# A change to a kernel

A Trainium2 kernel in raw Bass. Each change is traced through the code before it is run; then its result is given, and at the end why.

## The inputs

From the reference program:

~~~python
kernel_name = 'mk_lm_tower_d2_tok_ids768_r4_9f496f'
~~~

The reference program's inputs, by name, type and shape:

~~~text
x: int32 [4, 512]
L0_tok_tok_embed: float32 [50257, 768]
L0_tok_W1: float32 [192, 768]
L0_tok_b1: float32 [192]
L0_tok_W2: float32 [192, 192]
L0_tok_b2: float32 [192]
L0_attn_Wqkv: float32 [192, 576]
L0_attn_bqkv: float32 [576]
L0_attn_Wproj: float32 [192, 192]
L0_attn_bproj: float32 [192]
L0_attn_mean: float32 [192, 192]
L0_attn_logvar: float32 [192, 192]
L0_attn_mix_coef: float32 [192]
L0_ffn_ln1_w: float32 [192]
L0_ffn_ln1_b: float32 [192]
L0_ffn_ln2_w: float32 [192]
L0_ffn_ln2_b: float32 [192]
L0_ffn_attn_qkv_w: float32 [192, 576]
L0_ffn_attn_qkv_b: float32 [576]
L0_ffn_attn_proj_w: float32 [192, 192]
L0_ffn_attn_proj_b: float32 [192]
L0_ffn_w_g: float32 [192, 8]
L0_ffn_exp_fc_w: float32 [8, 192, 768]
L0_ffn_exp_fc_b: float32 [8, 1, 768]
L0_ffn_exp_proj_w: float32 [8, 768, 192]
L0_ffn_exp_proj_b: float32 [8, 1, 192]
L1_attn_Wq: float32 [192, 192]
L1_attn_bq: float32 [192]
L1_attn_Wk: float32 [192, 192]
L1_attn_bk: float32 [192]
L1_attn_Wv: float32 [192, 192]
L1_attn_bv: float32 [192]
L1_attn_Wo: float32 [192, 192]
L1_attn_bo: float32 [192]
L1_attn_lambda_q1: float32 [8]
L1_attn_lambda_k1: float32 [8]
L1_attn_lambda_q2: float32 [8]
L1_attn_lambda_k2: float32 [8]
L1_attn_subln_w: float32 [16]
L1_ffn_norm_scale: float32 [192]
L1_ffn_gate_w: float32 [16, 192]
L1_ffn_gate_b: float32 [16]
L1_ffn_mlp1_w: float32 [16, 768, 192]
L1_ffn_mlp1_b: float32 [16, 768]
L1_ffn_mlp2_w: float32 [16, 192, 384]
L1_ffn_mlp2_b: float32 [16, 192]
~~~

## The kernel

This version passes the check below. Parts that the changes do not touch are left out, as marked.

~~~python
from contextlib import ExitStack
import numpy as np
import concourse.bass as bass
from concourse import mybir
F32 = mybir.dt.float32
BF16 = mybir.dt.bfloat16
U32 = mybir.dt.uint32
I32 = mybir.dt.int32
ALU = mybir.AluOpType
ACT = mybir.ActivationFunctionType
AX = mybir.AxisListType
P = 128
B, S = 4, 512
N = B * S
NT = N // P
TPB = S // P
C = 192
HC = C // 2
# ... lines 19 to 23 left out
FRONT = 768
# ... lines 25 to 31 left out
def link(eng, sem, count, ins):
    count[0] += 1
    ins.then_inc(sem, 1)
    eng.wait_ge(sem, count[0])
class Slots:
# ... lines 37 to 43 left out
    def wait_ready(self, eng, n):
        eng.wait_ge(self.ready[n % self.size], n // self.size + 1)
def build_constants(nc, cx, sb, sem):
    k = {}
    par = k["par"] = {}
    for name in ("wq", "wk", "wv"):
        par[name] = sb("par_" + name, [HC, 2, C], F32)
    for name, shape in (("bq", [HC, 2]), ("bk", [HC, 2]), ("bkp", [P, 2]), ("bv", [P, C]), ("wo", [P, NC4, C]), ("bo", [P, C]),
                        ("gain", [P, C]), ("shift", [P, C]), ("subln", [P, 1]), ("neg_lambda", [P, 1])):
        par[name] = sb("par_" + name, shape, F32)
    k["ident"] = sb("ident", [P, P], F32)
    k["identb"] = sb("identb", [P, P], BF16)
    k["before"] = sb("before", [P, P], F32)
# ... lines 57 to 62 left out
    with nc.Block() as block:
        @block.gpsimd
        def _(pool):
            for name in ("wo", "subln"):
                nc.gpsimd.memset(par[name][:], 0.0)
            for name, value in (("ident", 0.0), ("identb", 0.0), ("before", 1.0), ("ones", 1.0), ("mask_qk", 0.0),
                                ("mask_kq", 0.0), ("sel_mean", 1.0 / HD)):
                last = nc.gpsimd.memset(k[name][:], value)
            last.then_inc(filled, 1)
# ... lines 72 to 87 left out
def embed(nc, k, sem, d, h, tab, neg_lambda, ahead):
    FK = FRONT // P
    RING = 2
    with ExitStack() as cx:
        def sb(name, shape, dt=F32):
            return cx.enter_context(nc.sbuf_tensor(name, shape, dt))
# ... lines 94 to 96 left out
        w1 = sb("w1", [P, FK, C])
        w2 = sb("w2", [HC, 2, C])
        b1 = sb("b1", [HC, 2])
        b2 = sb("b2", [P, C])
        rows = sb("rows", [P, RING * TPB, FRONT])
# ... lines 102 to 104 left out
        hid = ps("hid", [P, 2, S])
# ... lines 106 to 124 left out
        with nc.Block() as block:
            @block.sync
            def _(sp):
                sp.dma_start(ids[:], d["ids"]).then_inc(ids_in, 16)
                sp.dma_start(w1[:], d["tok_W1"]).then_inc(weights_in, 16)
                sp.dma_start(w2[:], d["tok_W2"]).then_inc(weights_in, 16)
                sp.dma_start(b1[:], d["tok_b1"]).then_inc(weights_in, 16)
# ... lines 132 to 185 left out
            def _(act_):
# ... lines 187 to 192 left out
                nc.scalar.activation(emix[:], mix[:], ACT.Exp, bias=neg_top[:], accum_out=esum[:]).then_inc(exp_ready, 1)
                nc.scalar.activation(tab[:, 0], logvar[:], ACT.Exp, scale=-0.5, bias=half_log2[:]).then_inc(scale_ready, 1)
# ... lines 195 to 207 left out
            def _(dve):
# ... lines 209 to 215 left out
                nc.vector.tensor_reduce(dots[:], prod[:], axis=AX.X, op=ALU.add).then_inc(dots_ready, 1)
# ... lines 217 to 253 left out
def normalise(nc, k, sem, tag, src, dst, dstT=None, gain=None, shift=None, inner=None, ahead=()):
    QT = NT // 4
    stats = k["stats"]
    with ExitStack() as cx:
        def sb(name, shape, dt=F32):
            return cx.enter_context(nc.sbuf_tensor(tag + name, shape, dt))
# ... lines 260 to 269 left out
        with nc.Block() as block:
# ... lines 271 to 276 left out
            def _(dve):
# ... lines 278 to 280 left out
                for t in range(NT):
                    last = nc.vector.bn_aggr(mv[:, t, :], stats[:, t, :])
# ... lines 283 to 290 left out
                for q in range(4):
                    tiles = range(q * QT, (q + 1) * QT)
                    out = inner if inner is not None else dst
                    for t in tiles:
                        if inner is None and gain is not None:
                            last = nc.vector.scalar_tensor_tensor(out=out[:, t, :], in0=src[:, t, :], scalar=mv[:, t, 0:1],
                                                                  in1=gain[:], op0=ALU.subtract, op1=ALU.mult)
                        else:
                            last = nc.vector.tensor_scalar(out[:, t, :], src[:, t, :], mv[:, t, 0:1], rstd[:, 0, t:t + 1],
                                                           ALU.subtract, ALU.mult)
                    if gain is None:
                        last.then_inc(quarter_ready, 1)
                        continue
                    do(last)
                    if inner is None:
                        for t in tiles:
                            last = nc.vector.scalar_tensor_tensor(out=dst[:, t, :], in0=dst[:, t, :], scalar=rstd[:, 0, t:t + 1],
                                                                  in1=shift[:], op0=ALU.mult, op1=ALU.add)
                        last.then_inc(quarter_ready, 1)
# ... lines 310 to 313 left out
                    for t in tiles:
                        last = nc.vector.scalar_tensor_tensor(out=dst[:, t, :], in0=inner[:, t, :], scalar=rstd[:, 1, t:t + 1],
                                                              in1=gain[:], op0=ALU.mult, op1=ALU.mult)
                    last.then_inc(quarter_ready if shift is None else scaled, 1)
# ... lines 318 to 326 left out
            def _(pe):
                for n in range(NT // 2 if dstT is not None else 0):
# ... lines 329 to 331 left out
                    for i in range(2):
                        for c in range(2):
                            at = (2 * c + i) * P
# ... lines 335 to 346 left out
def project_qkv(nc, k, sem, tag, xT, hd, q_pieces, k_pieces, vals, keys=None, guard=False, spill=(), spilled=None):
    with ExitStack() as cx:
        def sb(name, shape, dt=F32):
            return cx.enter_context(nc.sbuf_tensor(tag + name, shape, dt))
        wq, wk, wv, bq, bk, bkp, bv = (k["par"][x] for x in ("wq", "wk", "wv", "bq", "bk", "bkp", "bv"))
        R = 4
        x = sb("x", [HC, R, S])
        rest = sb("rest", [HC, R, S])
# ... lines 355 to 361 left out
        ones_set = sem(tag + "ones_set")
# ... lines 363 to 372 left out
        with nc.Block() as block:
            @block.sync
            def _(sp):
# ... lines 376 to 382 left out
                if spilled is not None:
                    h_words, h_home, vals_home = spill
                    sp.dma_start(h_home, h_words).then_inc(spilled, 16)
                    sp.wait_ge(ones_set, 2)
# ... lines 387 to 395 left out
            def _(pool):
                nc.gpsimd.memset(vals[:], 0.0).then_inc(ones_set, 1)
                pool.wait_ge(ones_set, 1)
                nc.gpsimd.memset(vals[:].rearrange("p t (h e) -> p (t h) e", e=VP)[:, :, HD:HD + 1], 1.0)\
                    .then_inc(ones_set, 1)
# ... lines 401 to 425 left out
            def _(dve):
# ... lines 427 to 431 left out
                for n, (what, c, b) in enumerate(items):
# ... lines 433 to 437 left out
                    if what == "v":
                        if c == 0:
                            dve.wait_ge(ones_set, 2)
# ... lines 441 to 463 left out
            def _(act):
                def whole(n):
# ... lines 466 to 469 left out
                    nc.scalar.activation(x[:, n % R, :], slot[n % 4][0:HC, :], ACT.Identity,
                                         bias=(bq if what == "q" else bk)[:, c:c + 1]).then_inc(ring.free[n % 4], 1)
                whole(0)
                for n in range(len(splits)):
# ... lines 474 to 479 left out
                    nc.scalar.activation(piece[1][:, r, :], rest[:, r, :], ACT.Copy).then_inc(mid_ready, 1)
def mixture_keys(nc, k, sem, tab, keys, k_pieces, row_buffers, h, vals, h_home, vals_home, spilled):
    G = 24
# ... lines 483 to 486 left out
    HALF = G // 2
    PAIRS_ALL = GROUPS * HALF
    OWN = 15
    RING = OWN + 4
# ... lines 491 to 498 left out
    with ExitStack() as cx:
        def sb(name, shape, dt=F32):
            return cx.enter_context(nc.sbuf_tensor("mk_" + name, shape, dt))
# ... lines 502 to 538 left out
        def wait_squared(eng, q, u):
            if by_pool(q):
                eng.wait_ge(squared_pool, pool_squares_before(q) + u + 1)
            else:
                eng.wait_ge(squared, 2 * q - pool_squares_before(q) + u + 1)
# ... lines 544 to 556 left out
        with nc.Block() as block:
            @block.scalar
            def _(act):
                def squares(q):
# ... lines 561 to 566 left out
                    for u in range(2):
                        nc.scalar.activation(pair(q)[:, u, :], keys[:, q // (C // 2), :], ACT.Square, scale=column(0, q, u),
                                             bias=column(1, q, u)).then_inc(squared, 1)
                def exps(q):
# ... lines 571 to 575 left out
                    for u in range(2):
                        nc.scalar.activation(pair(q)[:, u, :], pair(q)[:, u, :], ACT.Exp, scale=-1.0,
                                             bias=column(2, q, u)).then_inc(exped, 1)
# ... lines 579 to 599 left out
            def _(dve):
                def minimum(n, j):
# ... lines 602 to 605 left out
                    if n >= 2 and j == G - 1:
                        dve.wait_ge(dropped, n)
                        dve.wait_ge(off_pool, (n - 1) * (HALF - len(DVE_PAIRS)))
# ... lines 609 to 624 left out
                for n in range(GROUPS + 1):
                    if n:
                        dve.wait_ge(snapped, n)
                    for p in range(HALF):
# ... lines 629 to 633 left out
                        if n and p == SCALE_AT:
                            dve.wait_ge(alpha_ready, n)
                            dve.wait_ge(total_ready, n)
                            if n == 1:
                                dve.wait_ge(filled, 16 * sum(rows.shape[0] for rows in row_buffers) // (ZERO_TILES * P))
# ... lines 639 to 694 left out
                                mm = nc.tensor.matmul(total[n % 2][:, w:w + 512], k["ident"][:], pair(q)[:, u, w:w + 512],
                                                      start=p == 0 and u == 0, stop=False)
# ... lines 697 to 699 left out
                        mm = nc.tensor.matmul(total[n % 2][:, w:w + 512], k["ident"][:], scaled[:, w:w + 512],
                                              start=False, stop=True)
                    mm.then_inc(total_ready, 1)
            @block.sync
            def _(sp):
# ... lines 705 to 713 left out
                for ch in range(BLOCKS):
# ... lines 715 to 718 left out
                    for i in range(3):
                        rows = k_pieces.rearrange("b (p d) c (h s) -> p (d c h) b s", p=3, s=S)[i]
# ... lines 721 to 723 left out
                        else:
                            for b in range(0, B, 2):
                                part = piece[i][b * 32:b * 32 + 64, :]
                                sp.dma_start(rows[P:C, b:b + 2, :], part.rearrange("r (b s) -> r b s", s=S)).then_inc(stored, 16)
# ... lines 728 to 731 left out
def attend(nc, k, sem, tag, q_pieces, k_pieces, vals, yT, heads, scale, causal=False, sum_factor=1.0, neg_lambda=None,
# ... lines 733 to 742 left out
    R = 4
# ... lines 744 to 780 left out
    G = LAG + SLOTS * T + 10 + NORMS
# ... lines 782 to 792 left out
    with ExitStack() as cx:
        def sb(name, shape, dt=F32):
            return cx.enter_context(nc.sbuf_tensor(tag + name, shape, dt))
# ... lines 796 to 799 left out
        rest = sb("rest", [P, TPB, 4])
# ... lines 801 to 822 left out
        def wait_slot_free(eng, n):
            if n >= 2:
                eng.wait_ge(slot_free[n % 2], n // 2)
        def wait_slot_ready(eng, n):
            eng.wait_ge(slot_ready[n % 2], n // 2 + 1)
        def wait_slot_emptied(eng, n):
            eng.wait_ge(slot_free[n % 2], n // 2 + 1)
        with nc.Block() as block:
            @block.sync
            def _(sp):
# ... lines 833 to 845 left out
                for g in range(G):
                    if g and rows_at(g - 1) is not None:
                        t = rows_at(g - 1)
                        sp.wait_ge(taken, score_at["rows", t] + 1)
# ... lines 850 to 876 left out
            def _(pool):
# ... lines 878 to 886 left out
                for t in range(T + 4):
# ... lines 888 to 902 left out
                    if t < T:
                        for i in (SLOTS - 2, SLOTS - 1):
                            wait_slot_emptied(pool, ring["max", t * SLOTS + i])
                        if t:
                            pool.wait_ge(scored, score_at["rows", t - 1] + 1)
# ... lines 908 to 910 left out
                        nc.gpsimd.tensor_tensor(rest[:], top[:, t % 2], top_pieces[:, :, 0, :], ALU.subtract).then_inc(split, 1)
                        pool.wait_ge(split, base + 2)
                        nc.gpsimd.tensor_copy(top_pieces[:, :, 1, :], rest[:]).then_inc(split, 1)
# ... lines 914 to 1078 left out
def head_rms(nc, k, sem, yT, factor):
    items = [(c, b) for c in range(NC4) for b in range(B)]
    R = 4 * len(items)
    with ExitStack() as cx:
        def sb(name, shape, dt=F32):
            return cx.enter_context(nc.sbuf_tensor("hr_" + name, shape, dt))
# ... lines 1085 to 1097 left out
        with nc.Block() as block:
# ... lines 1099 to 1128 left out
            def _(pe):
                pe.wait_ge(selected, 2)
                last = len(items) - 1
                for n in range(len(items)):
                    pe.wait_ge(square_ready, n + 1)
                    nc.tensor.matmul(means[:], gather_sel[:, R - 4 - 4 * n:2 * R - 4 - 4 * n], square[:, n % 2, :],
                                     start=n == 0, stop=n == last).then_inc(gathered, 1)
# ... lines 1136 to 1141 left out
            def _(act):
                act.wait_ge(cleared, 1)
                act.wait_ge(gathered, len(items))
                nc.scalar.activation(root[:], means[:], ACT.Sqrt, bias=eps[0:R, :]).then_inc(root_ready, 1)
# ... lines 1146 to 1179 left out
def route(nc, k, sem, tag, d, x, xT, wg, bg, gate_in, E, K, capacity, tiles, x_rows, t, weight, comb):
    G = K if capacity else 1
# ... lines 1182 to 1184 left out
    with ExitStack() as cx:
        def sb(name, shape, dt=F32):
            return cx.enter_context(nc.sbuf_tensor(tag + name, shape, dt))
# ... lines 1188 to 1195 left out
        hot = sb("hot", [P, K, NT, E])
# ... lines 1197 to 1223 left out
        iotas, rows_kept = sem(tag + "iotas"), sem(tag + "rows_kept")
        logits_ready, chain, counted_ready, counts_ready, gap_ready, expo_ready = (sem(tag + x) for x in (
            "logits_ready", "chain", "counted_ready", "counts_ready", "gap_ready", "expo_ready"))
        with nc.Block() as block:
# ... lines 1228 to 1234 stand in the diff
                nc.gpsimd.iota(io_128[:], pattern=[[P, NT]], base=0, channel_multiplier=0,
                               allow_small_or_imprecise_dtypes=True)
                nc.gpsimd.iota(io_next[:], pattern=[[P, LIMITS]], base=P, channel_multiplier=0,
                               allow_small_or_imprecise_dtypes=True)
# ... lines 1239 to 1254 left out
                nc.tensor.matmul(acc_before[:, 0:G * NE], k["before"][:], cols, start=True, stop=True)
# ... lines 1256 to 1261 left out
            def _(dve):
# ... lines 1263 to 1276 left out
                for j in range(K):
                    do(V.tensor_reduce(best[:, j, :], logit[:], axis=AX.X, op=ALU.max))
# ... lines 1279 to 1281 left out
                    do(V.tensor_reduce(least[:], key[:], axis=AX.X, op=ALU.min))
                    do(V.tensor_tensor(hot[:, j], key[:], over_e(least[:]), ALU.is_equal))
                    if j < K - 1:
                        do(V.scalar_tensor_tensor(out=logit[:], in0=hot[:, j], scalar=-3e38, in1=logit[:],
                                                  op0=ALU.mult, op1=ALU.add))
                if capacity:
                    V.tensor_copy(counted[:], hot[:]).then_inc(counted_ready, 1)
                else:
                    do(V.tensor_tensor(same[:], hot[:, 0], hot[:, 1], ALU.add))
                    do(V.tensor_tensor(key[:], hot[:, 2], hot[:, 3], ALU.add))
                    V.tensor_tensor(counted[:, 0], same[:], key[:], ALU.add).then_inc(counted_ready, 1)
                for j in range(K):
                    last = V.tensor_tensor(gap[:, j], best[:, j], best[:, 0], ALU.subtract)
                last.then_inc(gap_ready, 1)
# ... lines 1296 to 1315 left out
                else:
                    count = a[:, 0, NT - 1, :].unsqueeze(2).to_broadcast([P, E, NT])
                    do(V.tensor_tensor(over[:], count, io_128[:].unsqueeze(1).to_broadcast([P, E, NT]), ALU.is_gt))
                    do(V.tensor_reduce(padded[:], over[:], axis=AX.X, op=ALU.add))
# ... lines 1320 to 1330 left out
                do(V.tensor_reduce(tile_f[:], past[:], axis=AX.X, op=ALU.add))
                do(V.tensor_scalar(tile_f[:], tile_f[:], float(E - 1), None, ALU.min))
                do(V.tensor_copy(tile_expert[:], tile_f[:]))
                for j in range(K):
                    g = j if capacity else 0
                    do(V.tensor_tensor(prod[:, j], hot[:, j], rank[:, g], ALU.mult))
                    do(V.tensor_tensor(prod2[:, j], hot[:, j], start[:].unsqueeze(1).to_broadcast(whole), ALU.mult))
                do(V.tensor_reduce(rank_k[:], prod[:], axis=AX.X, op=ALU.add))
                do(V.tensor_reduce(slot_k[:], prod2[:], axis=AX.X, op=ALU.add))
# ... lines 1340 to 1342 left out
                do(V.tensor_reduce(whole_k[:].rearrange("p k t -> p (k t)"), over_k[:], axis=AX.X, op=ALU.add))
# ... lines 1344 to 1355 left out
                do(V.tensor_tensor(comb[:], hot[:, 0], over_e(weight[:, 0]), ALU.mult))
                for j in range(1, K):
                    do(V.tensor_tensor(prod[:, j], hot[:, j], over_e(weight[:, j]), ALU.mult))
                    do(V.tensor_tensor(comb[:], comb[:], prod[:, j], ALU.add))
def list_tokens(nc, sem, tag, t, comb, x_rows, E, K, tiles):
    with ExitStack() as cx:
        def sb(name, shape, dt=F32):
            return cx.enter_context(nc.sbuf_tensor(tag + name, shape, dt))
# ... lines 1364 to 1367 left out
        part, token, get_f, absent, put_f = (sb(x, [P, tiles]) for x in ("part", "token", "get_f", "absent", "put_f"))
        listed = cx.enter_context(nc.psum_tensor(tag + "listed", [P, 2, 512], F32))
        tile_ready, part_ready, block_ready, used, chain, comb_kept = (sem(tag + x) for x in (
            "tile_ready", "part_ready", "block_ready", "used", "chain", "comb_kept"))
# ... lines 1372 to 1378 stand in the diff
                V = nc.vector
                for j in range(K):
                    r = j % 2
                    if j >= 2:
# ... lines 1383 to 1394 left out
                V.tensor_tensor(t["hot"][:], t["io_expert"][:].unsqueeze(1).to_broadcast([P, tiles, E]),
# ... lines 1396 to 1402 left out
                do(V.tensor_scalar(absent[:], token[:], 0.0, float(2 * N), ALU.is_equal, ALU.mult))
# ... lines 1404 to 1406 left out
            def _(act):
                for j in range(K):
# ... lines 1409 to 1412 left out
                    nc.scalar.activation(by_part[:, r], tile_hot[:, r], ACT.Identity, scale=t["from_one"][:]).then_inc(part_ready, 1)
            @block.tensor
            def _(pe):
                for j in range(K):
# ... lines 1417 to 1419 left out
                    for i in range(NT):
                        first, last = j == 0 and i == 0, j == K - 1 and i == NT - 1
                        nc.tensor.matmul(listed[:, 0, 0:tiles], row_hot[:, r, i, :], by_part[:, r, i, :], start=first, stop=last)
                        mm = nc.tensor.matmul(listed[:, 1, 0:tiles], row_hot[:, r, i, :], by_block[:, r, i, :], start=first, stop=last)
                    mm.then_inc(used, 1)
def experts(nc, k, sem, tag, d, E, F, A, swiglu, tiles, t, x_rows, sums, w2, weights_in):
    AC = A // P
    FH = F // 2
    LIMIT, ALPHA = 7.0, 1.702
    tile_expert = t["expert"]
    with ExitStack() as cx:
        def sb(name, shape, dt=F32):
            return cx.enter_context(nc.sbuf_tensor(tag + name, shape, dt))
# ... lines 1433 to 1444 stand in the diff
        gate = sb("gate", [P, 2, A]) if swiglu else None
        y = sb("y", [P, 2, C])
# ... lines 1447 to 1476 stand in the diff
                    for r in range(4):
                        load(4 * p + r, r)
            @block.gpsimd
            def _(pool):
                def gather(i):
                    if i >= 2:
                        pool.wait_ge(x_moved, i - 1)
                    pool.indirect_dma_start(out=xr[:, i % 2, :], out_offset=None, in_=x_rows,
                                            in_offset=bass.IndirectOffsetOnAxis(ap=t["get"][:, i:i + 1], axis=0))\
                        .then_inc(row_in[i % 2], 16)
                def scatter(i):
                    pool.wait_ge(y_moved, i + 1)
                    if i >= 2:
                        pool.wait_ge(sent[i % 2], 16 * (i // 2))
# ... lines 1491 to 1497 stand in the diff
                    if i + 4 < tiles:
                        gather(i + 4)
                    scatter(i)
                for par in range(2):
                    pool.wait_ge(sent[par], 16 * (tiles // 2))
            @block.tensor
            def _(pe):
                def turn_x(i, par, half):
# ... lines 1506 to 1526 stand in the diff
                    ge(pe, y_moved, i)
                    for c in range(AC):
                        mm = nc.tensor.matmul(y_ps[:, 0:C], act_sb[:, par, c * P:(c + 1) * P],
                                              w2_flat[:, bass.ds(e * (AC * C) + c * C, C)], start=c == 0, stop=c == AC - 1)
# ... lines 1531 to 1537 stand in the diff
                layer1(0, 0, 1)
                def body(i, r, turn, half):
                    par = r % 2
                    layer1(i, r, turn)
                    turn_x(i + 1, 1 - par, half)
                    layer2(i - 1, 1 - par, expert(i - 1))
                for i in range(1, 4):
                    body(i, i, 1, (i + 1) // 2)
                with pe.Fori(1, tiles // 4 - 1) as p:
                    for r in range(4):
                        body(4 * p + r, r, p + 1, 2 * p + (r + 1) // 2)
                for i in range(tiles - 4, tiles - 1):
                    body(i, i % 4, i // 4 + 1, (i + 1) // 2)
                last = tiles - 1
                layer1(last, 3, tiles // 4)
                layer2(last - 1, 0, expert(last - 1))
                layer2(last, 1, expert(last))
            @block.vector
            def _(dve):
# ... lines 1557 to 1577 stand in the diff
                                                   op0=ALU.add, op1=ALU.mult).then_inc(mix_ready, 1)
                    dve.wait_ge(mix_ready, i + 1)
                    dve.wait_ge(gate_ready, i + 1)
                    ge(dve, y_ready, i - 1)
                    nc.vector.tensor_tensor(act_sb[:, par, :], lin[:, par, :], gate[:, par, :], ALU.mult).then_inc(act_ready, 1)
# ... lines 1583 to 1606 stand in the diff
                    if not isinstance(half, int) or half > 0:
# ... lines 1608 to 1624 stand in the diff
    QUARTERS = 4
    TQ = NT // QUARTERS
    with ExitStack() as cx:
        def sb(name, shape, dt=F32):
            return cx.enter_context(nc.sbuf_tensor(tag + name, shape, dt))
# ... lines 1630 to 1639 left out
        with nc.Block() as block:
            @block.sync
            def _(sp):
                sp.dma_start(b2[:], d["b2"]).then_inc(b2_in, 16)
                for q in range(QUARTERS):
                    for i in range(2):
                        rows = sums[i][q * TQ * P:(q + 1) * TQ * P, :]
                        sp.dma_start(got[:, i, q * TQ:(q + 1) * TQ, :], rows.rearrange("(a p) c -> p a c", p=P))\
                            .then_inc(sums_in[q], 16)
            @block.tensor
            def _(pe):
                for q in range(QUARTERS):
                    for i in range(TQ):
                        mm = nc.tensor.transpose(turned_ps[0:E, q, i * P:(i + 1) * P], comb[:, q * TQ + i, :], k["ident"][:])
# ... lines 1654 to 1670 left out
            def _(pool):
                for q in range(QUARTERS):
                    part = slice(q * TQ, (q + 1) * TQ)
                    nc.gpsimd.tensor_tensor(base[:, part, :], first[:, part, :], second[:, part, :], ALU.add).then_inc(summed, 1)
            @block.vector
            def _(dve):
# ... lines 1677 to 1682 left out
                for q in range(QUARTERS):
                    part = slice(q * TQ, (q + 1) * TQ)
                    dve.wait_ge(sums_in[q], 32)
                    nc.vector.tensor_tensor(got[:, 0, part, :], got[:, 0, part, :], got[:, 1, part, :], ALU.add).then_inc(added, 1)
                for q in range(QUARTERS):
                    part = slice(q * TQ, (q + 1) * TQ)
# ... lines 1689 to 1691 left out
                        dve.wait_ge(combined, q)
                        for t in range((q - 1) * TQ, q * TQ):
                            nc.vector.bn_stats(k["stats"][:, t, :], out[:, t, :])
                dve.wait_ge(combined, QUARTERS)
# ... lines 1696 to 1702 stand in the diff
        weight = tables.sb(tag + "weight", [P, K, NT])
        comb = tables.sb(tag + "comb", [P, NT, E])
        w2 = tables.sb(tag + "w2", [P, E, A // P, C])
        weights_in = sem(tag + "weights_in")
        with scope() as tokens:
# ... lines 1708 to 1712 left out
            with scope() as turned:
                x = turned.sb(tag + "x", [P, NT, C])
                xT = turned.sb(tag + "xT", [HC, 2, N])
# ... lines 1716 to 1723 left out
                route(nc, k, sem, tag + "r_", d, x, xT, wg, bg, gate_in, E, K, capacity, tiles, x_rows, t, weight, comb)
            list_tokens(nc, sem, tag + "d_", t, comb, x_rows, E, K, tiles)
            experts(nc, k, sem, tag + "e_", d, E, F, A, swiglu, tiles, t, x_rows, sums, w2, weights_in)
        combine(nc, k, sem, tag + "c_", d, E, comb, sums, first, second, out)
# ... lines 1728 to 1734 left out
def tower(nc, d, out):
    with ExitStack() as cx:
        def sb(name, shape, dt=F32):
            return cx.enter_context(nc.sbuf_tensor(name, shape, dt))
        held = []
        def sem(name):
            held.append(nc.alloc_semaphore(name=name))
            return held[-1]
# ... lines 1743 to 1747 left out
        par = k["par"]
        h = sb("h", [P, NT, C])
        k["stats"] = sb("stats", [P, NT, 6])
        q_pieces, k_pieces = (nc.dram_tensor(n, (B, 3 * HD, NC4, 4 * S), BF16, kind="Internal").ap()
                              for n in ("q_pieces", "k_pieces"))
        q_pieces2 = nc.dram_tensor("q_pieces2", (B, 3 * HD // 2, NC4, 8 * S), BF16, kind="Internal").ap()
        k_pieces2 = nc.dram_tensor("k_pieces2", (B, 5 * HD // 2, NC4, 8 * S), BF16, kind="Internal").ap()
        tiles0, tiles1 = 8 * CAPACITY // P, 4 * NT + 16
        sums = [[nc.dram_tensor(f"m{m}_sums{i}", (N, C), F32, kind="Internal").ap() for i in range(2)] for m in range(2)]
# ... lines 1757 to 1791 left out
        def pre_norm_block():
            with scope() as ffn:
                x2 = ffn.sb("x2", [P, NT, C])
                with scope() as attn:
# ... lines 1796 to 1802 left out
                    attend(nc, k, sem, "a1_", q_pieces, k_pieces, vals, yT, NH, 1.0 / float(np.sqrt(HD)), causal=True,
                           ahead=output(d["ffn"]) + projection(d["diff"]) + affine(d["ffn"]["ln2_w"], d["ffn"]["ln2_b"]))
                    project_out(nc, k, sem, "o1_", yT, x1, x2)
                mixture_of_experts(nc, k, sem, "m0_", d["moe0"], scope,
                                   lambda x, xT, ahead: normalise(
                                       nc, k, sem, "n3_", x2, x, xT, par["gain"], par["shift"], ahead=ahead),
                                   E=8, K=2, F=4 * C, A=4 * C, swiglu=False, capacity=CAPACITY, tiles=tiles0, sums=sums[0],
# ... lines 1810 to 1824 left out
        def gated_experts():
            with scope() as moe:
                x = moe.sb("x4", [P, NT, C])
                mixture_of_experts(nc, k, sem, "m1_", d["moe1"], scope,
                                   lambda t, tT, ahead: normalise(nc, k, sem, "n6_", h, t, tT, par["gain"],
                                                                  inner=x, ahead=ahead),
                                   E=16, K=4, F=4 * C, A=2 * C, swiglu=True, capacity=None, tiles=tiles1, sums=sums[1],
# ... lines 1832 to 1840 left out
def kernel(**inputs):
    import concourse.bacc as _bacc
    from concourse.bass_utils import run_bass_kernel_spmd as _run
    a = {n: np.asarray(v) for n, v in inputs.items()}
    def halves(w):
        return w.reshape(2, HC, -1).transpose(1, 0, 2)
    def by_dim(heads):
        return np.arange(C).reshape(heads, C // heads).T.reshape(C)
    rows12, rows24 = by_dim(NH), by_dim(2 * NH)
    arrays = {}
    arrays["ids"] = a["x"].reshape(NT, P).T
    arrays["tok_embed"] = a["L0_tok_tok_embed"]
    arrays["tok_W1"] = a["L0_tok_W1"].T.reshape(FRONT // P, P, C).transpose(1, 0, 2)
    arrays["tok_W2"] = halves(a["L0_tok_W2"].T)
    arrays["tok_b1"] = a["L0_tok_b1"].reshape(2, HC).T
    arrays["tok_b2"] = a["L0_tok_b2"]
    w = a["L0_attn_Wqkv"].reshape(C, C, 3)
    bias = a["L0_attn_bqkv"].reshape(C, 3)
    for i, n in enumerate("qkv"):
        arrays[f"mix.W{n}"] = halves(w[:, :, i] if n == "v" else w[:, rows12, i])
    bq, bk = bias[rows12, 0], bias[rows12, 1]
    arrays["mix.bq"] = bq.reshape(2, HC).T
    arrays["mix.bk"] = bk.reshape(2, HC).T
    arrays["mix.bk_packed"] = np.stack([bk[0:P], np.concatenate([bk[P:C], bk[P:C]])], axis=1)
    arrays["mix.bv"] = bias[:, 2]
    arrays["mix.Wo"] = a["L0_attn_Wproj"]
    arrays["mix.bo"] = a["L0_attn_bproj"]
    arrays["mix_mean"] = a["L0_attn_mean"][rows12]
    arrays["mix_logvar"] = a["L0_attn_logvar"][rows12]
    arrays["mix_coef"] = a["L0_attn_mix_coef"]
    for g, p in (("ffn", "L0_ffn_"), ("diff", "L1_attn_")):
        for i, n in enumerate("qkv"):
# ... lines 1873 to 1876 left out
            if n != "v":
                rows = rows12 if g == "ffn" else rows24
                wn, bn = wn[:, rows], bn[rows]
            arrays[f"{g}.W{n}"] = halves(wn)
            arrays[f"{g}.b{n}"] = bn if n == "v" else bn.reshape(2, HC).T
    arrays["ffn.Wo"], arrays["ffn.bo"] = a["L0_ffn_attn_proj_w"], a["L0_ffn_attn_proj_b"]
    arrays["diff.Wo"], arrays["diff.bo"] = a["L1_attn_Wo"], a["L1_attn_bo"]
    for n in ("ln1_w", "ln1_b", "ln2_w", "ln2_b"):
# ... lines 1885 to 1907 stand in the diff
    nc = _bacc.Bacc("TRN2", target_bir_lowering=False, num_devices=1)
    d, feeds = {}, {}
    for n, v in arrays.items():
        name = "in_" + n.replace(".", "_")
        ap = nc.dram_tensor(name, v.shape, mybir.dt.from_np(v.dtype), kind="ExternalInput").ap()
# ... lines 1913 to 1918 left out
    out = nc.dram_tensor("out_0", (N, C), F32, kind="ExternalOutput").ap()
    tower(nc, d, out)
    r = _run(nc, [feeds], core_ids=[0])
    return r.results[0]["out_0"].reshape(B, S, C)
~~~

## The check

Each version is built for the chip and then run in the instruction-level simulator with its race detector on. The run must end, and the outputs must be finite and agree with the reference within bounds. A version can fail by a data race, a semaphore race, a deadlock, NaN or inf, wrong values, a read of memory that it has not written, or a refusal by the build. The simulator fills memory that was never written with NaN and refuses most reads of bytes that still belong to an earlier tile.

## Change 1, to the kernel above

~~~diff
--- before.py
+++ after.py
@@ -1228,7 +1228,8 @@
             @block.sync
             def _(sp):
                 sp.dma_start(x_rows[:, 0:C].rearrange("(a p) c -> p a c", p=P), x[:]).then_inc(rows_kept, 16)
-                sp.wait_ge(rows_kept, 16)
+                sp.dma_start(x_rows[:, C:2 * P].rearrange("(a p) c -> p a c", p=P), x[:, :, P:C]).then_inc(rows_kept, 16)
+                sp.wait_ge(rows_kept, 32)
             @block.gpsimd
             def _(pool):
                 nc.gpsimd.iota(io_e[:], pattern=[[1, E]], base=0, channel_multiplier=0, allow_small_or_imprecise_dtypes=True)
@@ -1372,7 +1373,7 @@
         with nc.Block() as block:
             @block.sync
             def _(sp):
-                sp.dma_start(x_rows[:, C:C + E].rearrange("(a p) e -> p a e", p=P), comb[:]).then_inc(comb_kept, 16)
+                sp.dma_start(x_rows[:, 2 * P:2 * P + E].rearrange("(a p) e -> p a e", p=P), comb[:]).then_inc(comb_kept, 16)
                 sp.wait_ge(comb_kept, 16)
             @block.vector
             def _(dve):
@@ -1433,12 +1434,13 @@
         def ps(name, shape, dt=F32):
             return cx.enter_context(nc.psum_tensor(tag + name, shape, dt))
         w2_flat = w2[:].rearrange("p e c f -> p (e c f)")
-        w1 = sb("w1", [HC + 1, 4, 2, F])
+        HALF = P // 2
+        w1 = sb("w1", [P, 4, F + FH + F // P])
         w1_in = [sem(f"{tag}w1_in{i}") for i in range(4)]
-        xr = sb("xr", [P, 2, C + E])
+        xr = sb("xr", [P, 2, 2 * P + E])
         picked = sb("picked", [P, 2, E])
         share = sb("share", [P, tiles])
-        xrT = sb("xrT", [HC + 1, 2, 2, P])
+        xrT = sb("xrT", [P, 2, 2, P])
         act_sb = sb("act_sb", [P, 2, A])
         glu = sb("glu", [P, 2, A]) if swiglu else None
         lin = sb("lin", [P, 2, A]) if swiglu else None
@@ -1447,30 +1449,35 @@
         xt_ps = ps("xt_ps", [P, 512])
         hid = [ps(f"hid{i}", [P, 2, 512]) for i in range(2)]
         y_ps = ps("y_ps", [P, 512])
-        ones_set, row_in = sem(tag + "ones_set"), [sem(f"{tag}row_in{i}") for i in range(2)]
+        row_in = [sem(f"{tag}row_in{i}") for i in range(2)]
         x_turned, x_moved, hid_ready, glu_ready, gate_ready, act_ready = (sem(tag + x) for x in (
             "x_turned", "x_moved", "hid_ready", "glu_ready", "gate_ready", "act_ready"))
         lin_ready, mix_ready, y_ready, y_moved, picked_ready, share_ready = (sem(tag + x) for x in (
             "lin_ready", "mix_ready", "y_ready", "y_moved", "picked_ready", "share_ready"))
+        lin_added = sem(tag + "lin_added")
         sent = [sem(f"{tag}sent{i}") for i in range(2)]
+        def bias(r, o, f):
+            at = F + FH + o * (FH // P) + f
+            return w1[:, r, at:at + 1]
         def ge(eng, s, value):
             if not isinstance(value, int) or value > 0:
                 eng.wait_ge(s, value)
         def steady(eng, body):
-            body(1, 1)
-            body(2, 0)
-            with eng.Fori(1, (tiles - 2) // 2) as p:
-                body(2 * p + 1, 1)
-                body(2 * p + 2, 0)
+            for i in range(1, 4):
+                body(i, i)
+            with eng.Fori(1, tiles // 4 - 1) as p:
+                for r in range(4):
+                    body(4 * p + r, r)
+            for i in range(tiles - 4, tiles - 1):
+                body(i, i % 4)
         with nc.Block() as block:
             @block.sync
             def _(sp):
                 def load(i, r):
                     if not isinstance(i, int) or i >= 4:
-                        sp.wait_ge(hid_ready, i - 3)
+                        sp.wait_ge(act_ready, i - 3)
                     e = sp.value_load(tile_expert[0:1, bass.ds(i, 1)], min_val=0, max_val=E - 1)
-                    sp.dma_start(w1[0:HC, r:r + 1, :, :], d["w1"][:, bass.ds(e, 1)]).then_inc(w1_in[r], 16)
-                    sp.dma_start(w1[HC:HC + 1, r:r + 1, 1, :], d["b1"][:, bass.ds(e, 1)]).then_inc(w1_in[r], 16)
+                    sp.dma_start(w1[:, r:r + 1, :], d["w1"][:, bass.ds(e, 1)]).then_inc(w1_in[r], 16)
                 for i in range(4):
                     load(i, i)
                 with sp.Fori(1, tiles // 4) as p:
@@ -1491,7 +1498,6 @@
                     pool.indirect_dma_start(out=sums[i % 2], out_offset=bass.IndirectOffsetOnAxis(ap=t["put"][:, i:i + 1], axis=0),
                                             in_=y[:, i % 2, :], in_offset=None, bounds_check=N - 1, oob_is_err=False,
                                             compute_op=ALU.add).then_inc(sent[i % 2], 16)
-                nc.gpsimd.memset(xrT[HC:HC + 1, :, :, :], 1.0).then_inc(ones_set, 1)
                 for i in range(4):
                     gather(i)
                 for i in range(tiles):
@@ -1506,21 +1512,22 @@
                     pe.wait_ge(row_in[par], 16 * (half + 1))
                     ge(pe, x_moved, i)
                     for c in range(2):
-                        mm = nc.tensor.transpose(xt_ps[0:HC, c * P:(c + 1) * P], xr[:, par, c * HC:(c + 1) * HC],
-                                                 k["ident"][:])
+                        mm = nc.tensor.transpose(xt_ps[:, c * P:(c + 1) * P], xr[:, par, c * P:(c + 1) * P], k["ident"][:])
                     mm.then_inc(x_turned, 1)
                 def layer1(i, r, turn):
                     par = r % 2
-                    pe.wait_ge(w1_in[r], 32 * turn)
+                    pe.wait_ge(w1_in[r], 16 * turn)
                     pe.wait_ge(x_moved, i + 1)
                     ge(pe, act_ready, i - 1)
                     for o in range(2):
                         for f in range(FH // P):
-                            for c in range(2):
-                                rows = HC + c
-                                mm = nc.tensor.matmul(hid[par][:, o, f * P:(f + 1) * P],
-                                                      w1[0:rows, r, c, o * FH + f * P:o * FH + (f + 1) * P],
-                                                      xrT[0:rows, par, c, :], start=c == 0, stop=c == 1)
+                            nc.tensor.matmul(hid[par][:, o, f * P:(f + 1) * P], w1[:, r, o * FH + f * P:o * FH + (f + 1) * P],
+                                             xrT[:, par, 0, :], start=f == 0, stop=False)
+                    for f in range(FH // P):
+                        for o in range(2):
+                            rows = slice(o * HALF, (o + 1) * HALF)
+                            mm = nc.tensor.matmul(hid[par][:, o, f * P:(f + 1) * P], w1[rows, r, F + f * P:F + (f + 1) * P],
+                                                  xrT[rows, par, 1, :], start=False, stop=f == FH // P - 1)
                     mm.then_inc(hid_ready, 1)
                 def layer2(i, par, e):
                     pe.wait_ge(act_ready, i + 1)
@@ -1531,7 +1538,6 @@
                     mm.then_inc(y_ready, 1)
                 def expert(i):
                     return pe.value_load(tile_expert[0:1, bass.ds(i, 1)], min_val=0, max_val=E - 1)
-                pe.wait_ge(ones_set, 1)
                 pe.wait_ge(weights_in, 16 * E)
                 turn_x(0, 0, 0)
                 turn_x(1, 1, 0)
@@ -1557,21 +1563,25 @@
                 def move_x(i, par):
                     dve.wait_ge(x_turned, i + 1)
                     ge(dve, hid_ready, i - 1)
-                    nc.vector.tensor_tensor(picked[:, par:par + 1, :], xr[:, par:par + 1, C:C + E], t["hot"][:, bass.ds(i, 1), :],
+                    nc.vector.tensor_tensor(picked[:, par:par + 1, :], xr[:, par:par + 1, 2 * P:2 * P + E], t["hot"][:, bass.ds(i, 1), :],
                                             ALU.mult).then_inc(picked_ready, 1)
-                    nc.vector.tensor_copy(xrT[0:HC, par, :, :], xt_ps[0:HC, 0:2 * P].rearrange("p (c t) -> p c t", c=2))\
+                    nc.vector.tensor_copy(xrT[:, par, :, :], xt_ps[:, 0:2 * P].rearrange("p (c t) -> p c t", c=2))\
                         .then_inc(x_moved, 1)
                     dve.wait_ge(picked_ready, i + 1)
                     nc.vector.tensor_reduce(share[:, bass.ds(i, 1)], picked[:, par, :], axis=AX.X, op=ALU.add)\
                         .then_inc(share_ready, 1)
-                def activate(i, par):
+                def activate(i, r):
                     if not swiglu:
                         return
+                    par = r % 2
                     dve.wait_ge(hid_ready, i + 1)
                     ge(dve, act_ready, i - 1)
-                    nc.vector.tensor_scalar(glu[:, par, :], hid[par][:, 0, 0:A], LIMIT, None, ALU.min).then_inc(glu_ready, 1)
-                    nc.vector.tensor_scalar(lin[:, par, :], hid[par][:, 1, 0:A], LIMIT, -LIMIT, ALU.min, ALU.max)\
-                        .then_inc(lin_ready, 1)
+                    for f in range(FH // P):
+                        last = nc.vector.tensor_scalar(glu[:, par, f * P:(f + 1) * P], hid[par][:, 0, f * P:(f + 1) * P],
+                                                       bias(r, 0, f), LIMIT, ALU.add, ALU.min)
+                    last.then_inc(glu_ready, 1)
+                    dve.wait_ge(lin_added, i + 1)
+                    nc.vector.tensor_scalar(lin[:, par, :], lin[:, par, :], LIMIT, -LIMIT, ALU.min, ALU.max).then_inc(lin_ready, 1)
                     dve.wait_ge(lin_ready, i + 1)
                     dve.wait_ge(glu_ready, i + 1)
                     nc.vector.scalar_tensor_tensor(out=lin[:, par, :], in0=lin[:, par, :], scalar=1.0, in1=glu[:, par, :],
@@ -1583,24 +1593,31 @@
                 move_x(0, 0)
                 move_x(1, 1)
                 activate(0, 0)
-                def body(i, par):
-                    move_x(i + 1, 1 - par)
-                    activate(i, par)
+                def body(i, r):
+                    move_x(i + 1, 1 - r % 2)
+                    activate(i, r)
                 steady(dve, body)
-                last = tiles - 1
-                activate(last, 1)
+                activate(tiles - 1, 3)
             @block.scalar
             def _(act):
-                def activate(i, par):
+                def activate(i, r):
+                    par = r % 2
+                    act.wait_ge(hid_ready, i + 1)
                     if swiglu:
+                        ge(act, act_ready, i - 1)
+                        for f in range(FH // P):
+                            last = nc.scalar.activation(lin[:, par, f * P:(f + 1) * P], hid[par][:, 1, f * P:(f + 1) * P],
+                                                        ACT.Identity, bias=bias(r, 1, f))
+                        last.then_inc(lin_added, 1)
                         act.wait_ge(glu_ready, i + 1)
-                        ge(act, act_ready, i - 1)
                         nc.scalar.activation(gate[:, par, :], glu[:, par, :], ACT.Sigmoid, scale=ALPHA).then_inc(gate_ready, 1)
                     else:
-                        act.wait_ge(hid_ready, i + 1)
                         ge(act, y_ready, i - 1)
-                        nc.scalar.activation(act_sb[:, par, :].rearrange("p (o f) -> p o f", o=2), hid[par][:, :, 0:FH],
-                                             ACT.Gelu).then_inc(act_ready, 1)
+                        for f in range(FH // P):
+                            for o in range(2):
+                                last = nc.scalar.activation(act_sb[:, par, o * FH + f * P:o * FH + (f + 1) * P],
+                                                            hid[par][:, o, f * P:(f + 1) * P], ACT.Gelu, bias=bias(r, o, f))
+                        last.then_inc(act_ready, 1)
                 def move_y(i, par, half):
                     act.wait_ge(y_ready, i + 1)
                     act.wait_ge(share_ready, i + 1)
@@ -1608,17 +1625,18 @@
                         act.wait_ge(sent[par], 16 * half)
                     nc.scalar.activation(y[:, par, :], y_ps[:, 0:C], ACT.Identity, scale=share[:, bass.ds(i, 1)]).then_inc(y_moved, 1)
                 activate(0, 0)
-                activate(1, 1)
-                move_y(0, 0, 0)
-                activate(2, 0)
-                move_y(1, 1, 0)
-                with act.Fori(1, (tiles - 2) // 2) as p:
-                    activate(2 * p + 1, 1)
-                    move_y(2 * p, 0, p)
-                    activate(2 * p + 2, 0)
-                    move_y(2 * p + 1, 1, p)
+                def body(i, r, half):
+                    activate(i, r)
+                    move_y(i - 1, 1 - r % 2, half)
+                for i in range(1, 4):
+                    body(i, i, (i - 1) // 2)
+                with act.Fori(1, tiles // 4 - 1) as p:
+                    for r in range(4):
+                        body(4 * p + r, r, 2 * p + (r - 1) // 2)
+                for i in range(tiles - 4, tiles - 1):
+                    body(i, i % 4, (i - 1) // 2)
                 last = tiles - 1
-                activate(last, 1)
+                activate(last, 3)
                 move_y(last - 1, 0, (last - 1) // 2)
                 move_y(last, 1, last // 2)
 def combine(nc, k, sem, tag, d, E, comb, sums, first, second, out):
@@ -1696,7 +1714,7 @@
                 for t in range(NT - TQ, NT):
                     nc.vector.bn_stats(k["stats"][:, t, :], out[:, t, :])
 def mixture_of_experts(nc, k, sem, tag, d, scope, prepare, E, K, F, A, swiglu, capacity, tiles, sums, first, second, out):
-    x_rows = nc.dram_tensor(tag + "x_rows", (N, C + E), F32, kind="Internal").ap()
+    x_rows = nc.dram_tensor(tag + "x_rows", (N, 2 * P + E), F32, kind="Internal").ap()
     with scope() as tables:
         t = {"get": tables.sb(tag + "get", [P, tiles], U32), "put": tables.sb(tag + "put", [P, tiles], U32),
              "expert": tables.sb(tag + "expert", [P, tiles], I32), "hot": tables.sb(tag + "hot", [P, tiles, E])}
@@ -1885,23 +1903,24 @@
         arrays["ffn." + n] = a["L0_ffn_" + n]
     arrays["diff.lambdas"] = np.stack([a["L1_attn_lambda_" + n] for n in ("q1", "q2", "k1", "k2")])
     arrays["diff.subln"] = a["L1_attn_subln_w"].reshape(HD, 1)
-    def first_layer(w):
+    def first_layer(w, bias):
         e, _, f = w.shape
-        return w.reshape(e, 2, HC, f).transpose(2, 0, 1, 3)
+        rest = w[:, P:C, :].reshape(e, C - P, 2, f // 2).transpose(0, 2, 1, 3).reshape(e, P, f // 2)
+        columns = bias.reshape(e, f // P, P).transpose(0, 2, 1)
+        return np.concatenate([w[:, 0:P, :], rest, columns], axis=2).transpose(1, 0, 2)
     def second_layer(w):
         e, f, _ = w.shape
         return w.reshape(e, f // P, P, C).transpose(0, 2, 1, 3)
     arrays["moe0.wg"] = halves(a["L0_ffn_w_g"])
-    arrays["moe0.w1"] = first_layer(a["L0_ffn_exp_fc_w"])
-    arrays["moe0.b1"] = a["L0_ffn_exp_fc_b"].reshape(1, 8, 4 * C)
+    arrays["moe0.w1"] = first_layer(a["L0_ffn_exp_fc_w"], a["L0_ffn_exp_fc_b"][:, 0, :])
     arrays["moe0.w2"] = second_layer(a["L0_ffn_exp_proj_w"])
     arrays["moe0.b2"] = a["L0_ffn_exp_proj_b"][:, 0, :]
     arrays["moe1.scale"] = a["L1_ffn_norm_scale"]
     arrays["moe1.wg"] = halves(a["L1_ffn_gate_w"].T)
     arrays["moe1.bg"] = a["L1_ffn_gate_b"]
     m1, mb1 = a["L1_ffn_mlp1_w"].transpose(0, 2, 1), a["L1_ffn_mlp1_b"]
-    arrays["moe1.w1"] = first_layer(np.concatenate([m1[:, :, 0::2], m1[:, :, 1::2]], axis=2))
-    arrays["moe1.b1"] = np.concatenate([mb1[:, 0::2], mb1[:, 1::2]], axis=1)[None]
+    arrays["moe1.w1"] = first_layer(np.concatenate([m1[:, :, 0::2], m1[:, :, 1::2]], axis=2),
+                                    np.concatenate([mb1[:, 0::2], mb1[:, 1::2]], axis=1))
     arrays["moe1.w2"] = second_layer(a["L1_ffn_mlp2_w"].transpose(0, 2, 1))
     arrays["moe1.b2"] = a["L1_ffn_mlp2_b"]
     arrays = {n: np.ascontiguousarray(v) for n, v in arrays.items()}
~~~

### Trace

1. Hunks in order.
   - `route`: a second DMA writes `x_rows[:, 192:256]` from `x[:, :, 128:192]`; the `rows_kept` wait goes from 16 to 32.
   - `list_tokens`: `comb` moves to columns 256 to 256+E.
   - `experts` tiles: `w1` becomes `[P, 4, F + FH + F // P]`, `xr` is `2 * P + E` wide, `xrT` has 128 partitions.
   - Semaphores and helpers: `ones_set` goes, `lin_added` comes, `bias` is new, `steady` runs by fours.
   - `load`: one DMA, released by `act_ready`.
   - Pool: the ones memset goes.
   - PE: 128-wide transposes, a `16 * turn` wait, split `layer1`.
   - DVE and ACT: bias applied outside the matmul, ACT loop rewritten.
   - DRAM and host: `x_rows` wider, `first_layer` packs weights and bias.

2. `x_rows` coverage. Columns 0:192 come from `x[:]`, 192:256 from the new DMA (64 wide on both sides), and 256:256+E from `comb`. The tensor is (N, 256+E), so every gathered byte has a writer. The two DMAs in `route` touch disjoint columns and only read `x`. Both add 16, and only the full 32 is awaited, so no partial count is used. Gather moves whole rows of 256+E into `xr`, whose width matches.

3. Host layout. Both calls use F=768, so FH=384 and FH//P=3. `rest` takes rows 128..191, shape (e,64,2,384), moved to (e,2,64,384) and flattened: partition `o*64+c`, column j holds w[128+c, o*384+j]. `columns[p, q]` is bias[q*128+p]. Width is 768+384+6=1158, equal to the tile and to the DMA shape `[P,1,1158]` on both sides. `bias(r,o,f)` reads column 1152+3o+f, so bias[o*384+f*128+p]. This is the wanted output row. `moe0` now takes `[:, 0, :]`, giving (8,768). The unseen argument lines 1913 to 1918 are not needed by this arithmetic.

4. Transposed x. Chunk c=1 takes `xr` columns 128..255, which hold x[128..191] twice. Thus `xrT` partitions 0..63 and 64..127 both hold x[128..191], and the o=1 matmul on partitions 64..127 meets its own copy. Stationary and moving operands start together at 0 or 64, legal row positions. With ones removed, does any partition of `xrT` stay unwritten? The copy `xrT[:, par, :, :]` from `xt_ps[:, 0:256]` fills all 128, and both transposes write all 128. The removed `ones_set` has no remaining waiter in the printed code.

5. PSUM bits. Is `start=f == 0` sufficient for three column blocks? For each o the bank is `hid[par][:, o]`, 2 KiB. The f=0 matmul clears the whole bank's bits over four quadrants and writes columns 0..127. For f=1,2 the bits are clear, so the output overwrites and sets them. The second pass then adds once per block. The Trainium skill's PSUM page states exactly this: clearing covers the bank, and a matmul without the flag overwrites where the bit is clear. Each bank sees one start and ends with a stop at f=2.

6. Row tiles. The second pass alternates rows 0..63 into bank o=0 and rows 64..127 into bank o=1. Could two row tiles meet in one bank? Each row tile keeps its own bank, for f=0,1,2, so none meet. The final matmul carries `hid_ready`; the TensorE page of the Trainium skill says matmuls complete in program order even when packed by row, so this one increment covers the other tile.

7. Slot reuse of `w1`. `load(4,0)` waits `act_ready` >= 1. For m0 that is the last Gelu of tile 0, after `hid_ready` 1 and after the earlier bias reads on the FIFO ScalarE queue. For m1 it is the DVE multiply of tile 0, which follows `mix_ready`, `glu_ready`, and `lin_added`; all bias readers and the matmuls precede it. Middle: load(40) waits 37, tile 36 done. `w1_in[r]` grows 16 per load; layer1(4) waits 32, layer1(79) waits 320 with turn 20. The following load cannot increment before the previous wait was passed, because `act_ready` comes after it. DVE and ACT see the bias bytes through `hid_ready`, itself after PE's `w1_in` wait.

8. Swiglu buffers. Tile i writes `lin[:, par]` on ACT after `act_ready` >= i-1, when the multiply of tile i-2 has read it. DVE clamps in place after `lin_added` >= i+1, then waits `lin_ready` before the mix. `glu` is written after the same `act_ready`; Sigmoid waits `glu_ready`. DVE reads bank o=0 and ACT bank o=1 of `hid[par]` concurrently, so banks differ. PE's next write to `hid[par]` waits `act_ready` i+1 for tile i+2, after both readers. The pointer bias with an immediate LIMIT is [P,1] fp32 and legal for add then min.

9. Gelu path. Six activations fill `act_sb` at o*384+f*128, covering 768 = A, after `y_ready` >= i-1. The increment sits on the last one, and bias and half match.

10. ACT trips. i=1,2,3 give move_y(0,0,0), move_y(1,1,0), move_y(2,0,1). p=1: r=0 gives move_y(3,1,1), since 2+(-1)//2=1; r=3 gives move_y(6,0,3). Each half equals tile//2, as before. With 80 tiles, p runs 1..18 covering tiles 4..75; then 76,77,78, then activate(79,3), move_y(78,0,39), move_y(79,1,39). DVE `steady` covers 1..78 and move_x up to 79. `tiles0` depends on a value left out; PE and load already walk tiles by fours.

11. Cycle question: does the new DVE wait on ACT close a loop? For tile i, ACT needs `hid_ready` i+1 and `act_ready` i-1, then gives `lin_added`; DVE has given `glu_ready` before waiting for it. ACT reaches activate(i) after move_y(i-2), which needs layer2(i-2), which needs `act_ready` i-1. PE's layer1(i) also needs only that count, and load(i) needs i-3. Each dependency points to an earlier tile or an earlier line, so it closes.

12. Remaining accesses. move_x(i) rewrites `xrT[par]` after `hid_ready` i-1, when layer1(i-2) has finished. Gather overwrites `xr` after `x_moved`, which follows the transpose and the `picked` read ahead of it on DVE. Space falls: `w1` goes from 24576 to 18528 bytes per partition, `xr` gains 512. One semaphore leaves and one enters.

13. Weighing. No fault was met. The riskiest new access is the bias read of a `w1` slot by ACT and DVE beside the refill DMA, closed by `sp.wait_ge(act_ready, i - 3)`. Next is the shared start flag per bank, closed by the bit rules. The forecast is a pass, with slight doubt over the split accumulation group.

Verdict before the run: it passes the check (chance of passing: 89 in 100).

### Result

The version passed the check. It also gave the right result on a Trainium2 chip.

## Why change 1 passed

A near version failed with a data race:

~~~text
RaceCondition: Single-core race (core 0)
WRITE(m0_e_w1) without proper synchronization with prior op READ(m0_e_w1) which is Activation instruction #1506, but this WRITE is only synchronized with Activation instructions through #1505. The current op is SDMA packets on HWDGE queue of SP (qSPDynamicHW) engines 0,1,2,3,4,5,6,7,8,9,10,11,12,13,14,15 (#585 on engine 0).
Prior Instruction I-15014 : ACT Activation wait:S[m0_e_hid_ready]>=1 out=[dt.float32@m0_e_act_sb_set:[[1536, 128], [1, 128]]] in=[dt.float32@m0_e_hid0_set:[[1024, 128], [1, 128]], dt.float32@m0_e_w1_set+1152:[[4632, 128], [1, 1]], 1, 0] func=ActivationFunctionType.Gelu 
[cut]
~~~

From that version to this one:

~~~diff
--- before.py
+++ after.py
@@ -1476,5 +1476,5 @@
                 def load(i, r):
                     if not isinstance(i, int) or i >= 4:
-                        sp.wait_ge(hid_ready, i - 3)
+                        sp.wait_ge(act_ready, i - 3)
                     e = sp.value_load(tile_expert[0:1, bass.ds(i, 1)], min_val=0, max_val=E - 1)
                     sp.dma_start(w1[:, r:r + 1, :], d["w1"][:, bass.ds(e, 1)]).then_inc(w1_in[r], 16)
~~~

The easiest place to break was reuse of a `w1` slot. The change puts the bias into the same slot: `at = F + FH + o * (FH // P) + f`, so 768 + 384 = 1152 is its first column. Before the change only the tensor engine read the weights and the bias row, and `hid_ready` on the last matmul freed the slot. Now ScalarE, and in the swiglu layer VectorE too, read the slot after `hid_ready`.

`sp.wait_ge(act_ready, i - 3)` keeps the refill behind them. In the Gelu layer `act_ready` sits on the last of six activations in one in-order queue. In the swiglu layer it sits on the multiply, which follows `mix_ready`, `glu_ready` and `lin_added`.

The near version waited on `hid_ready` there. Its message names a Gelu that waits `m0_e_hid_ready>=1` and reads `m0_e_w1_set+1152`, with one element per partition: the bias of slot 0, o=0, f=0. The unsynchronized write comes from the SP queue. It is likely `load(4, 0)`, whose wait was also `hid_ready` at 1; the message as printed does not name that instruction. One count released reader and overwriter together. The message gives the rule: a DMA's write must be synchronized with a compute engine's prior read of the same bytes.

The trace in hindsight. The forecast was right. Step 7 decided it: it asked who reads `w1` after `hid_ready` and closed both layers through `act_ready`; step 13 named this as the riskiest access. Step 11 is false in "layer1(i) also needs only that count": `layer1` also waits `w1_in[r]` at `16 * turn` and `x_moved` at `i + 1`. Neither closes a cycle, since `load(i)` waits only for `act_ready` at `i - 3`, and `turn_x(i)` and `move_x(i)` stand before tile i's `layer1` and `activate`. The pass settles in the simulator the doubt over the accumulation group with one start per bank, and the separately reported chip run gave the right result. The value of `tiles0` rested on a left-out constant, as step 10 says.

To carry over. When a change packs an operand for another engine into a prefetched weight slot, check that the refill waits on a count raised after the last reader on every engine, in each variant, and not on the matmul count that used to free the slot.
